# A change to a kernel

A Trainium2 kernel in raw Bass. Each change is traced through the code before it is run; then its result is given, and at the end why.

## The inputs

The reference program's inputs, by name, type and shape:

~~~text
x: float32 [16, 64, 128]
ctx_1024: float32 [16, 64, 128]
mask_BxS2_bk0: bool [16, 64]
L0_attn_x_proj_mu: float32 [128]
L0_attn_xl_w1: float32 [32, 128]
L0_attn_xl_w2: float32 [160, 32]
L0_attn_xl_b2: float32 [160]
L0_attn_x_out_w: float32 [128, 160]
L0_attn_x_bias: float32 [5, 128]
L0_attn_r_w: float32 [64, 128]
L0_attn_w_w1: float32 [64, 128]
L0_attn_w_w2: float32 [64, 64]
L0_attn_w_b: float32 [64]
L0_attn_k_w: float32 [64, 128]
L0_attn_v_w: float32 [128, 128]
L0_attn_g_w: float32 [128, 128]
L0_attn_bonus: float32 [4, 16]
L0_attn_gn_weight: float32 [128]
L0_attn_gn_bias: float32 [128]
L0_attn_o_w: float32 [128, 128]
L0_xattn_W_Q: float32 [128, 128]
L0_xattn_b_Q: float32 [128]
L0_xattn_W_K: float32 [128, 128]
L0_xattn_b_K: float32 [128]
L0_xattn_W_V: float32 [128, 128]
L0_xattn_b_V: float32 [128]
L0_xattn_W_O: float32 [128, 128]
L0_xattn_b_O: float32 [128]
L0_ffn_router_w1: float32 [128, 128]
L0_ffn_router_w2: float32 [128, 16]
L0_ffn_w1: float32 [16, 128, 256]
L0_ffn_w2: float32 [16, 128, 256]
L0_ffn_w3: float32 [16, 256, 128]
~~~

## The kernel

This version passes the check below. Parts that the changes do not touch are left out, as marked.

~~~python
from contextlib import ExitStack
import concourse.bass as bass
from concourse import mybir
F32 = mybir.dt.float32
BF16 = mybir.dt.bfloat16
U8 = mybir.dt.uint8
U32 = mybir.dt.uint32
F32R = mybir.dt.float32r
ALU = mybir.AluOpType
ACT = mybir.ActivationFunctionType
AX_X = mybir.AxisListType.X
P = 128
B, S, D = 16, 64, 128
NPAIR = B // 2
HP = NPAIR // 2
HT = HP * P
NH, DK, DV = 4, 16, 32
XH, XD = 16, 8
R = 32
E, DFF, CAP = 16, 256, 32
EG = 4
EPS = 1e-5
MASKED = -1e30
KRING = 2
WARM0 = 9
WRING = 4
ROWS = [0, 1]
GATHER = [(0, 0), (1, 0), (0, 1), (1, 1)]
GBANK = [2, 3, 4, 5]
GACT = [4] * (NPAIR // 2) + [3] * (NPAIR // 2)
AFTER = [dict(oT=6, proj=7, x2T=6, hr=7, lg=6), dict(oT=4, proj=5, x2T=4, hr=5, lg=7)]
TAIL = [dict(o=0, oT=2, proj=3, x1T=2, q=0), dict(o=7, oT=6, proj=7, x1T=6, q=7)]
TURN = [5] * 13 + [0, 1, 2]
LEVELS = [1, 2, 4, 8, 16, 32]
def decoder_kernel(nc, ap, cols, out):
    with ExitStack() as ctx:
        def sb(name, shape, dt=F32):
            return ctx.enter_context(nc.sbuf_tensor(name, shape, dt))
        def sem(name):
            return ctx.enter_context(nc.semaphore(name))
        def sbuf(stack):
            return lambda name, shape, dt=F32: stack.enter_context(nc.sbuf_tensor(name, shape, dt))
# ... lines 43 to 47 left out
        res = sb("res", [P, 2, HP, D])
        stats = sb("stats", [P, 2, HP, 6])
        mv = sb("mv", [P, 2, HP, 2])
        veps = sb("veps", [P, 2, HP])
        std = sb("std", [P, 2, HP])
        rstd = sb("rstd", [P, 2, HP])
        x1 = sb("x1", [P, 2, HP, D])
        x2 = sb("x2", [P, 2, HP, D])
        x3 = x1
# ... lines 57 to 132 left out
        def const(name):
            pack, rows, at, n = cols[name]
            return {"w0": w0, "wa": wa, "wb": wb, "cb": cb}[pack][0:rows, at:at + n]
        ident = const("ident")
        ps = ctx.enter_context(nc.psum_tensor("ps", [P, 8, 512], F32))
        def bank(hf, i):
            return ps[:, 4 * hf + i, :]
        ld_x, ld_w0, ld_wa, ld_xtm, ld_ctx, ld_wb = [sem(f"ld_x{hf}") for hf in range(2)], sem("ld_w0"), sem("ld_wa"), sem("ld_xtm"), sem("ld_ctx"), sem("ld_wb")
        ld_c, ld_e = sem("ld_c"), [sem(f"ld_e{q}") for q in range(2)]
        stored = sem("stored")
# ... lines 143 to 156 left out
        def _(sp):
            for hf in range(2):
                sp.dma_start(xT[:, 8 * hf:8 * hf + 8].rearrange("p b s -> p (b s)"), ap["xT"][:, HT * hf:HT * hf + HT]).then_inc(ld_x[hf], 16)
            sp.dma_start(ctxT[:].rearrange("p a b s -> p (a b s)"), ap["ctxT"]).then_inc(ld_ctx, 16)
            sp.dma_start(wb[:], ap["wb"]).then_inc(ld_wb, 16)
            sp.dma_start(cb[:], ap["cb"]).then_inc(ld_c, 16)
            sp.dma_start(key_mask[:], ap["key_mask"]).then_inc(ld_c, 16)
            sp.dma_start(x_tm[:], ap["x"].rearrange("(n a) s d -> (a s) n d", a=2)).then_inc(ld_xtm, 16)
            for k in range(E // 2):
                if 2 * k >= WRING:
                    sp.wait_ge(s["wl_done"], 2 * k - WRING + 2)
                at = 2 * k % WRING
                sp.dma_start(ew[:, at:at + 2].rearrange("p e w f -> p (e w f)"), ap["ew"][:, 2 * k * 3 * DFF:(2 * k + 2) * 3 * DFF]).then_inc(ld_e[k % 2], 16)
            for hf in range(2):
                sp.wait_ge(s["x3_done"], hf + 1)
                sp.dma_start(out[8 * hf:8 * hf + 8].rearrange("(n a) s d -> (a s) n d", a=2), x3[:, hf]).then_inc(stored, 16)
            sp.wait_ge(stored, 32)
        def token_delta(engine, hf):
            engine.wait_ge(ld_x[hf], 16)
            bs = slice(8 * hf, 8 * hf + 8)
            engine.tensor_tensor(delta[:, bs, 1:S], xT[:, bs, 0:S - 1], xT[:, bs, 1:S], ALU.subtract).then_inc(delta_done[hf], 1)
            engine.tensor_scalar(delta[:, bs, 0:1], xT[:, bs, 0:1], -1.0, None, ALU.mult).then_inc(delta_done[hf], 1)
        @block.tensor
        def _(pe):
            def stay_warm(n, b):
                for _ in range(n):
                    pe.matmul(ps[:, b, :], zeros[:, 0:P], zeros[:], start=True, stop=True)
# ... lines 184 to 205 left out
            def split(n, hf, w, b, at):
                src = shiftd[:, hf, n, :].rearrange("p (n a s) -> p a n s", a=2, s=S)
                for par in range(2):
                    mm = pe.matmul(bank(hf, b)[64 * par:64 * par + 64, at:at + HP * S], w, src[:, par],
                                   start=True, stop=True)
                return mm
# ... lines 212 to 237 left out
            def gates(hf):
                pe.wait_ge(shifted[hf], 5)
                for n in range(HP):
                    mm = pe.matmul(bank(hf, 0)[:, n * D:(n + 1) * D], shiftd[:, hf, 4, n * P:(n + 1) * P], const("g_wT"),
                                   start=True, stop=True)
                mm.then_inc(s["g_mm"], 1)
            def context_keys(hf):
                if hf == 0:
                    pe.wait_ge(ld_ctx, 16)
                    pe.wait_ge(ld_wb, 16)
                pe.wait_ge(s["expw_done"], hf + 1)
                for g in range(2):
                    for par in range(2):
                        mm = pe.matmul(bank(hf, 1)[64 * par:64 * par + 64, g * 256:(g + 1) * 256], const("W_K")[:, 64 * g:64 * g + 64],
                                       ctxT[:, HP * hf:HP * hf + HP, par, :], start=True, stop=True)
                mm.then_inc(s["kv_mm"], 1)
            def context_values(hf):
                pe.wait_ge(s["gate_done"], hf + 1)
                for b in range(8):
                    for hh in range(2):
                        mm = pe.matmul(bank(hf, 0)[64 * hh:64 * hh + 64, b * 64:b * 64 + 64], ctxT[:, HP * hf + b // 2, b % 2, :],
                                       const("W_V2")[:, hh * 64:hh * 64 + 64], start=True, stop=True)
                mm.then_inc(s["kv_mm"], 1)
# ... lines 261 to 292 left out
            for hf in range(2):
# ... lines 294 to 296 left out
                for q in range(HP):
                    if q % 2 == 1:
                        stay_warm(1, 1)
                    for h in range(NH):
                        for par in range(2):
                            rows = slice(64 * par, 64 * par + 64)
                            mm = pe.matmul(ps[:, TAIL[hf]["o"]][rows, q * D + h * DV:q * D + (h + 1) * DV], attT[rows, hf, q * NH + h, :],
                                           v_tm[rows, hf, q, h * DV:(h + 1) * DV], start=True, stop=True)
                mm.then_inc(s["o_mm"], 1)
            def transposes(b, src, signal):
                for q in range(HP):
                    mm = pe.transpose(ps[:, b, q * P:(q + 1) * P], src[:, q, :], ident)
                mm.then_inc(s[signal], 1)
            def project(hf, b, w):
                for q in range(HP):
                    mm = pe.matmul(ps[:, b, q * P:(q + 1) * P], oT[:, hf, q * P:(q + 1) * P], w, start=True, stop=True)
                mm.then_inc(s["proj_mm"], 1)
            for hf in range(2):
                stay_warm((24, 0)[hf], 1)
                pe.wait_ge(s["gout_done"], hf + 1)
                transposes(TAIL[hf]["oT"], gout[:, hf], "oT_mm")
                stay_warm(3, 1)
                pe.wait_ge(s["oT_done"], hf + 1)
                project(hf, TAIL[hf]["proj"], const("o_wT"))
            for hf in range(2):
                stay_warm((12, 0)[hf], 1)
                pe.wait_ge(s["x1_done"], hf + 1)
                transposes(TAIL[hf]["x1T"], x1[:, hf], "x1T_mm")
            for hf in range(2):
                pe.wait_ge(s["x1T_done"], hf + 1)
                src = xTn[:, hf, :].rearrange("p (n a s) -> p a n s", a=2, s=S)
                for g in range(2):
                    for par in range(2):
                        mm = pe.matmul(ps[64 * par:64 * par + 64, TAIL[hf]["q"], g * 256:(g + 1) * 256], const("W_Q")[:, 64 * g:64 * g + 64],
                                       src[:, par], start=True, stop=True)
                mm.then_inc(s["q_mm"], 1)
            pe.wait_ge(s["vhead_done"], 2)
            N2 = 2 * NPAIR
            def scores(i):
                q, g = i // 2, i % 2
                if i % NPAIR == 0:
                    pe.wait_ge(s["qdiag_done"], i // NPAIR + 1)
                if g == 0:
                    pe.wait_ge(s["khead_done"], q + 1)
                if i >= 2:
                    pe.wait_ge(s["scen_done"], i - 1)
                pe.matmul(ps[:, i % 2, :], qdiag[:, g, q, :], khead[:, g, q % KRING], start=True, stop=False)
                pe.matmul(ps[:, i % 2, :], const("parsel"), mask_row[:, q, None, :].broadcast_to([2, 8, S]),
                          start=False, stop=True).then_inc(s["s_mm"], 1)
            def weigh(i):
                q, g = i // 2, i % 2
                if i >= 2:
                    pe.wait_ge(s["pT_done"], i - 1)
                pe.wait_ge(s["prob_done"], i + 1)
                for c in range(4):
                    mm = pe.transpose(ps[:, 2 + i % 2, c * P:(c + 1) * P], prob[:, i % 2, c * P:(c + 1) * P], ident)
                mm.then_inc(s["pT_mm"], 1)
            def values(i):
                q, g = i // 2, i % 2
                pe.wait_ge(s["pT_done"], i + 1)
                if q >= 2 and g == 0:
                    pe.wait_ge(s["oatt_done"], q - 1)
                o = ps[:, 4 + q % 2, 0:288].rearrange("p (a c x) -> p a c x", a=2, c=8)
                for c in range(4):
                    mm = pe.matmul(o[:, :, 4 * g + c, :], probT[:, i % 2, c, :],
                                   vhead[:, q, :, 4 * g + c].rearrange("p a h x -> p a (h x)"), start=True, stop=True)
                mm.then_inc(s["pv_mm"], 1)
            def turn_outputs(hf):
                pe.wait_ge(s["oatt_done"], HP * hf + HP)
                transposes(AFTER[hf]["oT"], oatt[:, HP * hf:HP * hf + HP].rearrange("p n h d -> p n (h d)"), "oT_mm")
            def project_outputs(hf):
                pe.wait_ge(s["oT_done"], 2 + hf + 1)
                project(hf, AFTER[hf]["proj"], const("W_O"))
            def turn_x2(hf):
                pe.wait_ge(s["x2_done"], hf + 1)
                transposes(AFTER[hf]["x2T"], x2[:, hf], "x2T_mm")
            def router_hidden(hf):
                pe.wait_ge(s["x2T_done"], hf + 1)
                pe.matmul(ps[:, AFTER[hf]["hr"], :], const("router_w1"), xTn[:, hf, :], start=True, stop=True).then_inc(s["hr_mm"], 1)
            def router_logits(hf):
                pe.wait_ge(s["hr_done"], hf + 1)
                for second in range(2):
                    for g in range(4):
                        b = 2 * g + second
                        mm = pe.matmul(ps[2 * E * g:2 * E * g + 2 * E, AFTER[hf]["lg"], 0:S], const("router_w2")[:, (1 - second) * E:(3 - second) * E],
                                       hr[:, hf, b * S:(b + 1) * S], start=(second == 0), stop=(second == 1), skip_group_check=True)
                mm.then_inc(s["lg_mm"], 1)
            for i in range(N2 + 2):
                if i < N2:
                    scores(i)
                if 1 <= i < N2 + 1:
                    if i >= 14:
                        stay_warm(3, 6)
                    weigh(i - 1)
                if i >= 2:
                    values(i - 2)
                if i == 11:
                    turn_outputs(0)
                if i == 12:
# ... lines 396 to 398 left out
                if i == 17:
                    router_hidden(0)
            turn_outputs(1)
            stay_warm(3, 2)
            project_outputs(1)
            router_logits(0)
            stay_warm(18, 2)
            turn_x2(1)
            stay_warm(3, 2)
            router_hidden(1)
            def columns(hf):
                pe.wait_ge(s["lexp_done"], hf + 1)
                pe.wait_ge(s["dwgt_done"], hf + 1)
                b = AFTER[hf]["lg"]
                for eg in range(4):
                    pe.matmul(ps[:, b, 128 + eg * 8:136 + eg * 8], didx[:, hf, EG * eg:EG * eg + EG, :].rearrange("p e j -> p (e j)"),
                              const("bsel8b"), start=True, stop=True)
                    mm = pe.matmul(ps[:, b, 192 + eg * 8:200 + eg * 8], dwgt[:, hf, EG * eg:EG * eg + EG, :].rearrange("p e j -> p (e j)"),
                                   const("bsel8"), start=True, stop=True)
                mm.then_inc(s["col_mm"], 1)
            def row(q):
                if q % HP == 0:
                    pe.wait_ge(s["didx_done"], q // HP + 1)
                if q >= 2:
                    pe.wait_ge(s["pick_done"], q - 1)
                pe.matmul(ps[:, ROWS[q % 2], :], const("bsel")[:, (q % HP) * P:(q % HP + 1) * P],
                          didx[:, q // HP].rearrange("p e j -> p (e j)"), start=True, stop=True).then_inc(s["row_mm"], 1)
            def gather(q):
# ... lines 427 to 430 left out
                for k, (par, part) in enumerate(GATHER):
                    rows = slice(64 * par, 64 * par + 64)
                    if q >= 1:
                        if k < GACT[q - 1]:
                            pe.wait_ge(s["xg_act"], sum(GACT[:q - 1]) + k + 1)
                        else:
                            pe.wait_ge(s["xg_dve"], q - NPAIR // 2)
                    if k == 0:
                        stay_warm(1, GBANK[0])
# ... lines 440 to 462 left out
            pe.wait_ge(s["xg_act"], sum(GACT))
            pe.wait_ge(s["xg_dve"], NPAIR // 2)
            stay_warm(2, 0)
            def three(out_ps, w_at, rhs_h, rhs_l, first, last):
                w_h, w_l = wh[:, w_at[0], w_at[1], w_at[2]], wl[:, w_at[0], w_at[1], w_at[2]]
                pe.matmul(out_ps, w_h, rhs_h, start=first, stop=False)
                pe.matmul(out_ps, w_h, rhs_l, start=False, stop=False)
                return pe.matmul(out_ps, w_l, rhs_h, start=False, stop=last)
            def up(e):
                pe.wait_ge(s["wl_done"], e + 1)
                for f in range(2):
                    fs = slice(f * P, (f + 1) * P)
                    r_h, r_l = (x[:, e].rearrange("p b j -> p (b j)") for x in (xh, xl))
                    if e >= 1:
                        pe.wait_ge(s["sg_done"], 2 * (e - 1) + f + 1)
                    three(ps[:, 2 * f, :], (e % 3, 0, fs), r_h, r_l, True, True).then_inc(s["gate_mm"], 1)
                    if e >= 1:
                        pe.wait_ge(s["hid_done"], 2 * (e - 1) + f + 1)
                    three(ps[:, 2 * f + 1, :], (e % 3, 1, fs), r_h, r_l, True, True).then_inc(s["up_mm"], 1)
            def down(e):
                if e >= 1:
                    pe.wait_ge(s["yT_done"], e)
                for f in range(2):
                    pe.wait_ge(s["hl_done"], 2 * e + f + 1)
                    mm = three(ps[:, 4, :], (e % 3, 2, slice(f * P, (f + 1) * P)), hid_h[:, e % 2, f, :], hid_l[:, e % 2, f, :], f == 0, f == 1)
                mm.then_inc(s["y_mm"], 1)
            def turn(k):
                eg, t = k // 4, k % 4
                pe.wait_ge(s["yT_done"], EG * eg + EG)
                if 1 <= k <= 12:
                    pe.wait_ge(s["y_done"], k)
                for b in range(4):
                    mm = pe.transpose(ps[:, TURN[k], b * P:(b + 1) * P],
                                      yT[:, eg % 2, 4 * t + b].rearrange("p e j -> p (e j)"), ident)
                mm.then_inc(s["yTT_mm"], 1)
            def put(k):
                eg, t = k // 4, k % 4
                if k < 12:
                    pe.wait_ge(s["y_done"], k + 1)
                elif k % 2 == 0:
                    pe.wait_ge(s["y_done"], 13 + (k - 12) // 2)
                else:
                    pe.wait_ge(s["y_act"], 1 + (k - 12) // 2)
                if k == 0:
                    pe.wait_ge(s["pcol_done"], 2)
                if k % 2 == 0:
                    pe.wait_ge(s["place_done"], k // 2 + 1)
                for b in range(4):
                    bb = 4 * t + b
                    q, par = bb // 2, bb % 2
                    mm = pe.matmul(ps[64 * par:64 * par + 64, 6 + q // HP, (q % HP) * D:(q % HP + 1) * D], place[:, eg, bb, :], y[:, k % 4, b, :],
                                   start=(eg == 0 and q % HP == 0), stop=(eg == 3), skip_group_check=True)
                mm.then_inc(s["moe_mm"], 1)
# ... lines 516 to 520 left out
                if e >= 5:
                    turn(e - 5)
                if e >= 1:
                    down(e - 1)
                if e == 1:
                    columns(1)
            for k in range(12, 16):
                turn(k)
            for k in range(11, 16):
                put(k)
        @block.gpsimd
        def _(pool):
            done = [0]
            def link(ins):
                done[0] += 1
                ins.then_inc(pool_chain, 1)
                pool.wait_ge(pool_chain, done[0])
            for t in (kbonus, kdecay):
                pool.memset(t[:], 0.0).then_inc(s["zeroed"], 1)
            pool.memset(minus_half[:], -0.5).then_inc(s["eps_done"], 1)
            pool.memset(eps[:], EPS).then_inc(s["eps_done"], 1)
            token_delta(pool, 1)
            xh = xT[:].rearrange("p (f b) s -> p f (b s)", f=2)
# ... lines 544 to 551 left out
            for lv in range(5):
                n = LEVELS[lv]
                for hf in range(2):
# ... lines 555 to 562 left out
                    tot = total[lv][:, hf].rearrange("p g (b two) -> p g b two", two=2)
                    pool.tensor_tensor(total[lv + 1][:, hf], tot[:, :, :, 0], tot[:, :, :, 1], ALU.mult).then_inc(s["upd_t"], 1)
                    pool.wait_ge(s["upd_t"], 2 * lv + hf + 1)
                    for par in range(2):
# ... lines 567 to 577 left out
            for hf in range(2):
                half_gate = gate_t[:, hf].rearrange("p (q d) -> p q d", d=D)
                pool.wait_ge(s["ghalf_done"], hf + 1)
                pool.tensor_tensor(gate[:, hf].rearrange("p (q d) -> p q d", d=D), half_gate,
                                   const("gnw")[:, None, :].broadcast_to([P, HP, D]), ALU.mult).then_inc(s["gw_done"], 1)
                pool.wait_ge(s["gw_done"], hf + 1)
                pool.tensor_tensor(half_gate, half_gate, const("gnb")[:, None, :].broadcast_to([P, HP, D]), ALU.mult).then_inc(s["gb_done"], 1)
            pool.wait_ge(s["eps_done"], 2)
            def inverse_deviation(k, hf):
                pool.wait_ge(s["veps_done"], 2 * (k - 1) + hf + 1)
                pool.tensor_tensor(rstd[:, hf], veps[:, hf], minus_half[:], ALU.pow).then_inc(s["rstd_done"], 1)
            for hf in range(2):
                pool.wait_ge(s["kc_done"], hf + 1)
                for q in range(HP):
                    if hf == 0 and q == KRING:
                        for h2 in range(2):
                            pool.wait_ge(s["x1T_mm"], h2 + 1)
                            pool.tensor_tensor(x1[:, h2], x1[:, h2], const("b_O")[:, None, :].broadcast_to([P, HP, D]), ALU.add).then_inc(s["x1b_done"], 1)
                    if HP * hf + q >= KRING:
                        pool.wait_ge(s["s_mm"], 2 * (HP * hf + q - KRING) + 2)
                    for g in range(2):
                        kq = kc[:, hf, g, q, None, :].broadcast_to([P, 8, S])
                        mm = pool.tensor_tensor(khead[:, g, q % KRING], kq, const("hm8")[:, :, None].broadcast_to([P, 8, S]), ALU.mult)
                    mm.then_inc(s["khead_done"], 1)
            for hf in range(2):
                inverse_deviation(1, hf)
                pool.wait_ge(s["x2h_done"], hf + 1)
                pool.tensor_tensor(x2l[:, hf], x2[:, hf], x2h[:, hf].bitcast(F32), ALU.subtract).then_inc(s["x2l_done"], 1)
            def rest_of_weights(e):
                pool.wait_ge(s["wh_done"], e + 1)
                pool.tensor_tensor(wl[:, e % 3], ew[:, e % WRING], wh[:, e % 3].bitcast(F32), ALU.subtract).then_inc(s["wl_done"], 1)
            for hf in range(2):
                pool.wait_ge(s["topw_done"], hf + 1)
                pool.tensor_tensor(dwgt[:, hf], topw[:, hf, None, :].broadcast_to([P, E, CAP]),
                                   const("hme")[:, :, None].broadcast_to([P, E, CAP]), ALU.mult).then_inc(s["dwgt_done"], 1)
            for e in range(E):
                rest_of_weights(e)
                if 5 <= e < 13:
                    eg, hf = (e - 5) // 2, (e - 5) % 2
                    pool.wait_ge(s["eq_done"], e - 4)
                    pl = place[:, eg, 8 * hf:8 * hf + 8, :]
                    pool.tensor_tensor(pl, pl, pcol[:, hf, 1, eg, :, None].broadcast_to([P, 8, S]), ALU.mult).then_inc(s["place_done"], 1)
            for hf in range(2):
                inverse_deviation(2, hf)
        @block.scalar
        def _(act):
            done = [0]
            def link(ins):
                done[0] += 1
                ins.then_inc(act_chain, 1)
                act.wait_ge(act_chain, done[0])
# ... lines 629 to 634 left out
            for hf in range(2):
                act.wait_ge(s["mix_mm"], 2 * hf + 1)
                act.activation(mixA[:, hf, :], bank(hf, 1), ACT.Tanh, bias=const("xl_b2")).then_inc(s["mixA_done"], 1)
                act.wait_ge(s["mix_mm"], 2 * hf + 2)
                act.activation(mixB[:, hf, :], bank(hf, 2), ACT.Tanh, bias=const("xl_b24")).then_inc(s["mixB_done"], 1)
            act.wait_ge(ld_wa, 16)
            for hf in range(2):
# ... lines 642 to 660 left out
            def decays(hf):
                act.wait_ge(s["w2_mm"], hf + 1)
                act.activation(expw[:, hf, :], bank(hf, 1)[:, 0:HP * S], ACT.Exp, bias=const("w_b")).then_inc(s["expw_done"], 1)
                act.wait_ge(s["expw_done"], hf + 1)
                for h in range(NH):
                    tt = total[0][:, hf].rearrange("p (q h) s -> p q h s", h=NH)[:, :, h, :]
                    mm = act.activation(tt, expw[:, hf, :].rearrange("p (q s) -> p q s", s=S), ACT.Exp, scale=-1.0)
                mm.then_inc(s["tot_ready"], 1)
# ... lines 669 to 698 left out
            for hf in range(2):
                act.wait_ge(s["gvar_done"], hf + 1)
                act.activation(gstd[:, hf], gvar[:, hf], ACT.Sqrt, bias=eps[:], scale=1.0 / DV).then_inc(s["gstd_done"], 1)
            def copy_T(dst, hf, b, mm_sem, k, done_sem):
                act.wait_ge(s[mm_sem], k)
                act.activation(dst[:, hf, :], ps[:, b, :], ACT.Copy).then_inc(s[done_sem], 1)
            for hf in range(2):
                copy_T(oT, hf, TAIL[hf]["oT"], "oT_mm", hf + 1, "oT_done")
            for hf in range(2):
                act.wait_ge(s["var_done"], hf + 1)
                act.activation(std[:, hf], mv[:, hf, :, 1], ACT.Sqrt, bias=eps[:]).then_inc(s["std_done"], 1)
            for hf in range(2):
                copy_T(xTn, hf, TAIL[hf]["x1T"], "x1T_mm", hf + 1, "x1T_done")
            act.wait_ge(s["const_done"], 1)
            act.wait_ge(s["zeroed"], 4)
            def queries(hf):
                act.wait_ge(s["q_mm"], hf + 1)
                for g in range(2):
                    for par in range(2):
                        rows = slice(64 * par, 64 * par + 64)
                        mm = act.activation(qdiag[rows, g, HP * hf:HP * hf + HP, 64 * par:64 * par + 64],
                                            ps[rows, TAIL[hf]["q"], 256 * g:256 * g + 256].rearrange("p (q s) -> p q s", s=S),
                                            ACT.Identity, bias=bqs[rows, g:g + 1], scale=XD ** -0.5)
                mm.then_inc(s["qdiag_done"], 1)
            queries(0)
            N2 = 2 * NPAIR
            for i in range(N2 + 1):
                if i == 12:
                    copy_T(oT, 0, AFTER[0]["oT"], "oT_mm", 3, "oT_done")
                if i < N2:
# ... lines 729 to 737 left out
                        act.wait_ge(s["pv_mm"], i - 2)
                    act.activation(probT[:, (i - 1) % 2].rearrange("p c q -> p (c q)"), ps[:, 2 + (i - 1) % 2, :], ACT.Copy).then_inc(s["pT_done"], 1)
            def router_tanh(hf):
                act.wait_ge(s["hr_mm"], hf + 1)
                act.activation(hr[:, hf, :], ps[:, AFTER[hf]["hr"], :], ACT.Tanh, scale=0.5).then_inc(s["th_done"], 1)
            def round_x2(hf):
                act.wait_ge(s["x2_done"], hf + 1)
                act.activation(x2h[:, hf], x2[:, hf], ACT.Copy).then_inc(s["x2h_done"], 1)
            def router_exp(hf):
                act.wait_ge(s["lmax_done"], hf + 1)
                act.activation(lexp[:, hf, :], ps[:, AFTER[hf]["lg"], 0:S], ACT.Exp, bias=lmax[:, hf:hf + 1], scale=0.5,
                               accum_out=lsum[:, hf:hf + 1]).then_inc(s["lexp_done"], 1)
            def round_weights(e):
                act.wait_ge(ld_e[e // 2 % 2], 16 * (e // 4 + 1))
                if e >= 3:
                    act.wait_ge(s["y_mm"], e - 2)
                act.activation(wh[:, e % 3], ew[:, e % WRING], ACT.Copy).then_inc(s["wh_done"], 1)
            def gathered(q):
                for k in range(GACT[q]):
                    par, part = GATHER[k]
                    act.wait_ge(s["xg_mm"], 4 * q + k + 1)
                    act.activation((xh, xl)[part][:, :, 2 * q + par, :], ps[:, GBANK[k], :].rearrange("p (e j) -> p e j", e=E),
                                   ACT.Copy).then_inc(s["xg_act"], 1)
# ... lines 761 to 794 left out
            act.wait_ge(s["yTT_mm"], 14)
            act.wait_ge(s["moe_mm"], 10)
            act.activation(y[:, 1].rearrange("p b d -> p (b d)"), ps[:, TURN[13], :], ACT.Copy).then_inc(s["y_act"], 1)
            act.wait_ge(s["yTT_mm"], 16)
            act.wait_ge(s["moe_mm"], 12)
            act.activation(y[:, 3].rearrange("p b d -> p (b d)"), ps[:, TURN[15], :], ACT.Copy).then_inc(s["y_act"], 1)
        @block.vector
        def _(dve):
            done = [0]
            def link(ins):
                done[0] += 1
                ins.then_inc(dve_chain, 1)
                dve.wait_ge(dve_chain, done[0])
# ... lines 808 to 812 left out
            for hf in range(2):
                dve.wait_ge(delta_done[hf], 2)
                dve.scalar_tensor_tensor(lerp[:, hf, :], dh[:, hf], const("mu"), xh[:, hf], ALU.mult, ALU.add).then_inc(s["lerp_done"], 1)
            link(dve.memset(attT[:], 0.0))
            dve.wait_ge(ld_c, 32)
# ... lines 818 to 820 left out
            for n in range(5):
                for hf in range(2):
                    dve.wait_ge(s["x2_mm"], 2 * n + hf + 1)
                    dve.scalar_tensor_tensor(shiftd[:, hf, n, :], bank(hf, slot[n]), const("x_bias")[:, n:n + 1], dh[:, hf],
                                             ALU.add, ALU.mult).then_inc(s["muls_done"], 1)
                dve.wait_ge(s["muls_done"], 2 * n + 1)
                dve.tensor_tensor(shiftd[:, 0, n, :], shiftd[:, 0, n, :], xh[:, 0], ALU.add).then_inc(shifted[0], 1)
            for hf in range(2):
                dve.wait_ge(s["r_mm"], hf + 1)
                rps = bank(hf, 3)[:, 0:HP * S].rearrange("p (q s) -> p q s", s=S)
                dve.tensor_tensor(rdecay[:, hf].rearrange("p (q h) s -> p q h s", h=NH), rps[:, :, None, :].broadcast_to([P, HP, NH, S]),
                                  const("hm4")[:, None, :, None].broadcast_to([P, HP, NH, S]), ALU.mult).then_inc(s["rx_ready"], 1)
            def gate_of(hf):
                dve.wait_ge(s["gate_t_done"], hf + 1)
                dve.scalar_tensor_tensor(gate[:, hf, :], gate_t[:, hf, :], 1.0, bank(hf, 0), ALU.add, ALU.mult).then_inc(s["gate_done"], 1)
            def context_values(hf):
                if hf == 0:
                    dve.wait_ge(pool_chain, 2)
                dve.wait_ge(s["kv_mm"], 2 + hf + 1)
                for hh in range(2):
                    rows = slice(64 * hh, 64 * hh + 64)
                    dst = vhead[rows, HP * hf:HP * hf + HP, :, :, hh, 0:XD].rearrange("p n a c x -> p (n a) c x")
                    mm = dve.tensor_tensor(dst, bank(hf, 0)[rows].rearrange("p (b c x) -> p b c x", c=8, x=XD),
                                           const("b_V")[rows].rearrange("p (c x) -> p c x", c=8)[:, None].broadcast_to([64, 8, 8, XD]), ALU.add)
                mm.then_inc(s["vhead_done"], 1)
            dve.wait_ge(ld_wb, 16)
            masks = const("masks").bitcast(U32).rearrange("p (l n) -> p l n", l=7)
            for step in range(7):
                n = LEVELS[max(step - 1, 0)]
                for hf in range(2):
# ... lines 851 to 853 left out
                    src = bank(hf, 2 + step % 2).rearrange("p (g b n) -> p g b n", g=HP * NH, n=n)
                    dve.copy_predicated(dst, msk, src).then_inc(s["att_done"], 1)
                    if 1 <= step <= 5:
                        lv = step - 1
# ... lines 858 to 864 left out
                        tt = total[lv][:, hf].rearrange("p g (b two) -> p g b two", two=2)[:, :, :, 0]
                        dve.tensor_tensor(rd, rd, tt[:, :, :, None].broadcast_to([P, HP * NH, S // (2 * n), n]), ALU.mult).then_inc(s["upd_r"], 1)
                if step == 2:
                    gate_of(0)
# ... lines 869 to 873 left out
            for hf in range(2):
# ... lines 875 to 877 left out
                dve.scalar_tensor_tensor(gcen[:, hf], gsum[:, hf, :, None].broadcast_to([P, HP * NH, DV]), -1.0 / DV, o,
                                         ALU.mult, ALU.add).then_inc(s["gcen_done"], 1)
            for hf in range(2):
                dve.wait_ge(s["gsq_done"], hf + 1)
                dve.reduce_sum(gvar[:, hf], gsq[:, hf], AX_X).then_inc(s["gvar_done"], 1)
            for hf in range(2):
                dve.wait_ge(s["gw_done"], hf + 1)
                gc = gcen[:, hf].rearrange("p g v -> p (g v)")
                dve.tensor_tensor(gc, gc, gate[:, hf, :], ALU.mult).then_inc(s["gcw_done"], 1)
            for hf in range(2):
                dve.wait_ge(s["gstd_done"], hf + 1)
# ... lines 889 to 895 left out
            def residual(k, hf, b, other):
                link(dve.tensor_tensor(res[:, hf], ps[:, b].rearrange("p (q d) -> p q d", q=HP), other, ALU.add))
                for q in range(HP):
                    mm = dve.bn_stats(stats[:, hf, q, :], res[:, hf, q, :])
                link(mm)
                for q in range(HP):
                    mm = dve.bn_aggr(mv[:, hf, q, :], stats[:, hf, q, :])
                if k == 0:
                    mm.then_inc(s["var_done"], 1)
                    return
                link(mm)
                dve.tensor_scalar(veps[:, hf], mv[:, hf, :, 1], EPS, None, ALU.add).then_inc(s["veps_done"], 1)
            def normalise(k, hf, dst, signal):
                if k == 0:
                    dve.wait_ge(s["std_done"], hf + 1)
                    link(dve.reciprocal(rstd[:, hf], std[:, hf]))
                else:
                    dve.wait_ge(s["rstd_done"], 2 * (k - 1) + hf + 1)
                for q in range(HP):
                    mm = dve.tensor_scalar(dst[:, hf, q, :], res[:, hf, q, :], mv[:, hf, q, 0:1], rstd[:, hf, q:q + 1],
                                           ALU.subtract, ALU.mult)
                mm.then_inc(s[signal], 1)
            dve.wait_ge(ld_xtm, 16)
            for hf in range(2):
                dve.wait_ge(s["proj_mm"], hf + 1)
                residual(0, hf, TAIL[hf]["proj"], x_tm[:, HP * hf:HP * hf + HP, :])
            for hf in range(2):
                normalise(0, hf, x1, "x1_done")
            def divide(q):
                dve.wait_ge(s["pv_mm"], 2 * q + 2)
                for par in range(2):
                    rows = slice(64 * par, 64 * par + 64)
                    o = ps[rows, 4 + q % 2, 144 * par:144 * par + 144].rearrange("p (h x) -> p h x", x=XD + 1)
                    mm = dve.reciprocal(oden[rows, q % 2], o[:, :, XD])
                link(mm)
                for par in range(2):
                    rows = slice(64 * par, 64 * par + 64)
                    o = ps[rows, 4 + q % 2, 144 * par:144 * par + 144].rearrange("p (h x) -> p h x", x=XD + 1)
                    mm = dve.tensor_tensor(oatt[rows, q], o[:, :, 0:XD], oden[rows, q % 2, :, None].broadcast_to([64, XH, XD]), ALU.mult)
                mm.then_inc(s["oatt_done"], 1)
            def residual_x1(hf):
                dve.wait_ge(s["proj_mm"], 2 + hf + 1)
                dve.wait_ge(s["x1b_done"], hf + 1)
                residual(1, hf, AFTER[hf]["proj"], x1[:, hf])
            for i in range(2 * NPAIR):
# ... lines 941 to 945 left out
                if i >= 2:
                    dve.wait_ge(s["prob_done"], i - 1)
                dve.tensor_tensor(scen[:, i % 2], sc, smax[:, i % 2, :, None].broadcast_to([P, 8, S]), ALU.subtract).then_inc(s["scen_done"], 1)
                if i >= 4 and i % 2 == 0:
                    divide(i // 2 - 2)
# ... lines 951 to 954 left out
            def router_gate(hf):
                dve.wait_ge(s["th_done"], hf + 1)
                dve.scalar_tensor_tensor(hr[:, hf, :], hr[:, hf, :], 1.0, ps[:, AFTER[hf]["hr"], :], ALU.add, ALU.mult).then_inc(s["hr_done"], 1)
            def router_max(hf):
                dve.wait_ge(s["lg_mm"], hf + 1)
                link(dve.tensor_reduce(lmax[:, hf:hf + 1], ps[:, AFTER[hf]["lg"], 0:S], AX_X, ALU.max))
                dve.tensor_scalar(lmax[:, hf:hf + 1], lmax[:, hf:hf + 1], -0.5, None, ALU.mult).then_inc(s["lmax_done"], 1)
            def router_softmax(hf):
                dve.wait_ge(s["lexp_done"], hf + 1)
                link(dve.reciprocal(lrec[:, hf:hf + 1], lsum[:, hf:hf + 1]))
                link(dve.tensor_scalar(pr[:, hf, 0], lexp[:, hf, :], lrec[:, hf:hf + 1], None, ALU.mult))
            def best_eight(hf, k):
                k8 = slice(8 * k, 8 * k + 8)
                link(dve.max(topv[:, hf, k8], pr[:, hf, k % 2]))
                link(dve.max_index(topi[:, hf, k8], topv[:, hf, k8], pr[:, hf, k % 2]))
                if k < CAP // 8 - 1:
                    link(dve.match_replace(pr[:, hf, (k + 1) % 2], topv[:, hf, k8], pr[:, hf, k % 2], -1.0))
            def positions(hf):
                link(dve.tensor_copy(topf[:, hf], topi[:, hf]))
                dve.tensor_tensor(didx[:, hf], topf[:, hf, None, :].broadcast_to([P, E, CAP]),
                                  const("hme")[:, :, None].broadcast_to([P, E, CAP]), ALU.mult).then_inc(s["didx_done"], 1)
            def weight_sum(hf):
                return dve.reduce_sum(tsum[:, hf:hf + 1], topv[:, hf], AX_X)
            def weight_sum_guard(hf):
                return dve.tensor_scalar(tsum[:, hf:hf + 1], tsum[:, hf:hf + 1], 1e-9, None, ALU.add)
            def weight_sum_inverse(hf):
                return dve.reciprocal(tsum[:, hf:hf + 1], tsum[:, hf:hf + 1])
            def normalised_weights(hf):
                dve.tensor_scalar(topw[:, hf], topv[:, hf], tsum[:, hf:hf + 1], None, ALU.mult).then_inc(s["topw_done"], 1)
            def columns(hf):
                dve.wait_ge(s["col_mm"], hf + 1)
                dve.tensor_copy(pcol[:, hf].rearrange("p a g b -> p a (g b)"),
                                ps[:, AFTER[hf]["lg"], 128:256].rearrange("p (a x) -> p a x", a=2)[:, :, 0:32]).then_inc(s["pcol_done"], 1)
            def gathered(q):
                par, part = GATHER[3]
                dve.wait_ge(s["xg_mm"], 4 * q + 4)
                dve.tensor_copy((xh, xl)[part][:, :, 2 * q + par, :], ps[:, GBANK[3], :].rearrange("p (e j) -> p e j", e=E)).then_inc(s["xg_dve"], 1)
            def make_pick(q):
                dve.wait_ge(s["row_mm"], q + 1)
                if q >= 2:
                    dve.wait_ge(s["xg_mm"], 4 * (q - 1))
                dve.tensor_scalar(pick[:, q % 2, :], ps[:, ROWS[q % 2], :], const("tcol"), None, ALU.is_equal).then_inc(s["pick_done"], 1)
# ... lines 997 to 1031 left out
            def copy_y(k):
                dve.wait_ge(s["yTT_mm"], k + 1)
                if k >= 4:
                    dve.wait_ge(s["moe_mm"], k - 3)
                dve.tensor_copy(y[:, k % 4].rearrange("p b d -> p (b d)"), ps[:, TURN[k], :]).then_inc(s["y_done"], 1)
            for e in range(E):
                for f in range(2):
                    dve.wait_ge(s["sg_done"], 2 * e + f + 1)
                    dve.wait_ge(s["up_mm"], 2 * e + f + 1)
                    if e >= 1:
                        dve.wait_ge(s["hl_done"], 2 * (e - 1) + f + 1)
                    dve.tensor_tensor(hid[:, f, :], sg[:, f, :], ps[:, 2 * f + 1, :], ALU.mult).then_inc(s["hid_done"], 1)
                for f in range(2):
                    dve.wait_ge(s["hh_done"], 2 * e + f + 1)
                    dve.tensor_tensor(hid_l[:, e % 2, f, :], hid[:, f, :], hid_h[:, e % 2, f, :].bitcast(F32), ALU.subtract).then_inc(s["hl_done"], 1)
                if e == 2:
                    for hf in range(2):
# ... lines 1049 to 1064 left out
def kernel(**inputs):
# ... lines 1066 to 1071 left out
    def put(pack, name, a):
        a = np.asarray(a)
        a = a.reshape(a.shape[0], -1)
        full = np.zeros((P, a.shape[1]), a.dtype)
        full[:a.shape[0]] = a
        cols[name] = (pack, a.shape[0], sum(x.shape[1] for x in packs[pack]), a.shape[1])
        packs[pack].append(full)
# ... lines 1079 to 1112 left out
    put("wb", "b_Q", np.tile(i["xattn_b_Q"].reshape(2, 64), (1, 2)).T)
    put("wb", "b_K", np.tile(i["xattn_b_K"].reshape(2, 64), (1, 2)).T)
# ... lines 1115 to 1133 left out
        src = tok[:, None]
# ... lines 1135 to 1151 left out
    ap = {k: nc.dram_tensor("in_" + k, v.shape, mybir.dt.from_np(v.dtype), kind="ExternalInput").ap() for k, v in arrays.items()}
    out = nc.dram_tensor("out_0", (B, S, D), F32, kind="ExternalOutput").ap()
# ... lines 1154 to 1157 left out
~~~

## The check

Each version is built for the chip and then run in the instruction-level simulator with its race detector on. The run must end, and the outputs must be finite and agree with the reference within bounds. A version can fail by a data race, a semaphore race, a deadlock, NaN or inf, wrong values, a read of memory that it has not written, or a refusal by the build. The simulator fills memory that was never written with NaN and refuses most reads of bytes that still belong to an earlier tile.

## Change 1, to the kernel above

~~~diff
--- before.py
+++ after.py
@@ -167,10 +167,11 @@
                     sp.wait_ge(s["wl_done"], 2 * k - WRING + 2)
                 at = 2 * k % WRING
                 sp.dma_start(ew[:, at:at + 2].rearrange("p e w f -> p (e w f)"), ap["ew"][:, 2 * k * 3 * DFF:(2 * k + 2) * 3 * DFF]).then_inc(ld_e[k % 2], 16)
-            for hf in range(2):
-                sp.wait_ge(s["x3_done"], hf + 1)
-                sp.dma_start(out[8 * hf:8 * hf + 8].rearrange("(n a) s d -> (a s) n d", a=2), x3[:, hf]).then_inc(stored, 16)
-            sp.wait_ge(stored, 32)
+            for u in range(4):
+                sp.wait_ge(s["x3_done"], 2 * u + 2)
+                sp.dma_start(out[4 * u:4 * u + 4].rearrange("(n a) s d -> (a s) n d", a=2),
+                             x3[:, u // 2, 2 * (u % 2):2 * (u % 2) + 2]).then_inc(stored, 16)
+            sp.wait_ge(stored, 64)
         def token_delta(engine, hf):
             engine.wait_ge(ld_x[hf], 16)
             bs = slice(8 * hf, 8 * hf + 8)
@@ -303,8 +304,10 @@
                             mm = pe.matmul(ps[:, TAIL[hf]["o"]][rows, q * D + h * DV:q * D + (h + 1) * DV], attT[rows, hf, q * NH + h, :],
                                            v_tm[rows, hf, q, h * DV:(h + 1) * DV], start=True, stop=True)
                 mm.then_inc(s["o_mm"], 1)
-            def transposes(b, src, signal):
+            def transposes(b, src, signal, pairs_of=None, before=0):
                 for q in range(HP):
+                    if pairs_of:
+                        pe.wait_ge(s[pairs_of], before + q + 1)
                     mm = pe.transpose(ps[:, b, q * P:(q + 1) * P], src[:, q, :], ident)
                 mm.then_inc(s[signal], 1)
             def project(hf, b, w):
@@ -320,8 +323,7 @@
                 project(hf, TAIL[hf]["proj"], const("o_wT"))
             for hf in range(2):
                 stay_warm((12, 0)[hf], 1)
-                pe.wait_ge(s["x1_done"], hf + 1)
-                transposes(TAIL[hf]["x1T"], x1[:, hf], "x1T_mm")
+                transposes(TAIL[hf]["x1T"], x1[:, hf], "x1T_mm", "x1_done", HP * hf)
             for hf in range(2):
                 pe.wait_ge(s["x1T_done"], hf + 1)
                 src = xTn[:, hf, :].rearrange("p (n a s) -> p a n s", a=2, s=S)
@@ -334,8 +336,8 @@
             N2 = 2 * NPAIR
             def scores(i):
                 q, g = i // 2, i % 2
-                if i % NPAIR == 0:
-                    pe.wait_ge(s["qdiag_done"], i // NPAIR + 1)
+                if i % NPAIR < 2:
+                    pe.wait_ge(s["qdiag_done"], 2 * (i // NPAIR) + g + 1)
                 if g == 0:
                     pe.wait_ge(s["khead_done"], q + 1)
                 if i >= 2:
@@ -368,8 +370,7 @@
                 pe.wait_ge(s["oT_done"], 2 + hf + 1)
                 project(hf, AFTER[hf]["proj"], const("W_O"))
             def turn_x2(hf):
-                pe.wait_ge(s["x2_done"], hf + 1)
-                transposes(AFTER[hf]["x2T"], x2[:, hf], "x2T_mm")
+                transposes(AFTER[hf]["x2T"], x2[:, hf], "x2T_mm", "x2_done", HP * hf)
             def router_hidden(hf):
                 pe.wait_ge(s["x2T_done"], hf + 1)
                 pe.matmul(ps[:, AFTER[hf]["hr"], :], const("router_w1"), xTn[:, hf, :], start=True, stop=True).then_inc(s["hr_mm"], 1)
@@ -386,7 +387,7 @@
                     scores(i)
                 if 1 <= i < N2 + 1:
                     if i >= 14:
-                        stay_warm(3, 6)
+                        stay_warm(2, 6)
                     weigh(i - 1)
                 if i >= 2:
                     values(i - 2)
@@ -402,7 +403,7 @@
             stay_warm(3, 2)
             project_outputs(1)
             router_logits(0)
-            stay_warm(18, 2)
+            stay_warm(15, 2)
             turn_x2(1)
             stay_warm(3, 2)
             router_hidden(1)
@@ -524,10 +525,15 @@
                     down(e - 1)
                 if e == 1:
                     columns(1)
-            for k in range(12, 16):
-                turn(k)
-            for k in range(11, 16):
-                put(k)
+            put(11)
+            turn(12)
+            turn(13)
+            put(12)
+            turn(14)
+            put(13)
+            turn(15)
+            put(14)
+            put(15)
         @block.gpsimd
         def _(pool):
             done = [0]
@@ -583,8 +589,8 @@
                 pool.wait_ge(s["gw_done"], hf + 1)
                 pool.tensor_tensor(half_gate, half_gate, const("gnb")[:, None, :].broadcast_to([P, HP, D]), ALU.mult).then_inc(s["gb_done"], 1)
             pool.wait_ge(s["eps_done"], 2)
-            def inverse_deviation(k, hf):
-                pool.wait_ge(s["veps_done"], 2 * (k - 1) + hf + 1)
+            def inverse_deviation(hf):
+                pool.wait_ge(s["veps_done"], hf + 1)
                 pool.tensor_tensor(rstd[:, hf], veps[:, hf], minus_half[:], ALU.pow).then_inc(s["rstd_done"], 1)
             for hf in range(2):
                 pool.wait_ge(s["kc_done"], hf + 1)
@@ -600,7 +606,7 @@
                         mm = pool.tensor_tensor(khead[:, g, q % KRING], kq, const("hm8")[:, :, None].broadcast_to([P, 8, S]), ALU.mult)
                     mm.then_inc(s["khead_done"], 1)
             for hf in range(2):
-                inverse_deviation(1, hf)
+                inverse_deviation(hf)
                 pool.wait_ge(s["x2h_done"], hf + 1)
                 pool.tensor_tensor(x2l[:, hf], x2[:, hf], x2h[:, hf].bitcast(F32), ALU.subtract).then_inc(s["x2l_done"], 1)
             def rest_of_weights(e):
@@ -617,8 +623,6 @@
                     pool.wait_ge(s["eq_done"], e - 4)
                     pl = place[:, eg, 8 * hf:8 * hf + 8, :]
                     pool.tensor_tensor(pl, pl, pcol[:, hf, 1, eg, :, None].broadcast_to([P, 8, S]), ALU.mult).then_inc(s["place_done"], 1)
-            for hf in range(2):
-                inverse_deviation(2, hf)
         @block.scalar
         def _(act):
             done = [0]
@@ -704,9 +708,11 @@
                 act.activation(dst[:, hf, :], ps[:, b, :], ACT.Copy).then_inc(s[done_sem], 1)
             for hf in range(2):
                 copy_T(oT, hf, TAIL[hf]["oT"], "oT_mm", hf + 1, "oT_done")
-            for hf in range(2):
-                act.wait_ge(s["var_done"], hf + 1)
+            def deviation(k, hf):
+                act.wait_ge(s["var_done"], k + hf + 1)
                 act.activation(std[:, hf], mv[:, hf, :, 1], ACT.Sqrt, bias=eps[:]).then_inc(s["std_done"], 1)
+            for hf in range(2):
+                deviation(0, hf)
             for hf in range(2):
                 copy_T(xTn, hf, TAIL[hf]["x1T"], "x1T_mm", hf + 1, "x1T_done")
             act.wait_ge(s["const_done"], 1)
@@ -719,7 +725,7 @@
                         mm = act.activation(qdiag[rows, g, HP * hf:HP * hf + HP, 64 * par:64 * par + 64],
                                             ps[rows, TAIL[hf]["q"], 256 * g:256 * g + 256].rearrange("p (q s) -> p q s", s=S),
                                             ACT.Identity, bias=bqs[rows, g:g + 1], scale=XD ** -0.5)
-                mm.then_inc(s["qdiag_done"], 1)
+                    mm.then_inc(s["qdiag_done"], 1)
             queries(0)
             N2 = 2 * NPAIR
             for i in range(N2 + 1):
@@ -741,7 +747,7 @@
                 act.wait_ge(s["hr_mm"], hf + 1)
                 act.activation(hr[:, hf, :], ps[:, AFTER[hf]["hr"], :], ACT.Tanh, scale=0.5).then_inc(s["th_done"], 1)
             def round_x2(hf):
-                act.wait_ge(s["x2_done"], hf + 1)
+                act.wait_ge(s["x2_done"], HP * hf + HP)
                 act.activation(x2h[:, hf], x2[:, hf], ACT.Copy).then_inc(s["x2h_done"], 1)
             def router_exp(hf):
                 act.wait_ge(s["lmax_done"], hf + 1)
@@ -798,6 +804,8 @@
             act.wait_ge(s["yTT_mm"], 16)
             act.wait_ge(s["moe_mm"], 12)
             act.activation(y[:, 3].rearrange("p b d -> p (b d)"), ps[:, TURN[15], :], ACT.Copy).then_inc(s["y_act"], 1)
+            for hf in range(2):
+                deviation(2, hf)
         @block.vector
         def _(dve):
             done = [0]
@@ -900,21 +908,20 @@
                 link(mm)
                 for q in range(HP):
                     mm = dve.bn_aggr(mv[:, hf, q, :], stats[:, hf, q, :])
-                if k == 0:
+                if k != 1:
                     mm.then_inc(s["var_done"], 1)
                     return
                 link(mm)
                 dve.tensor_scalar(veps[:, hf], mv[:, hf, :, 1], EPS, None, ALU.add).then_inc(s["veps_done"], 1)
             def normalise(k, hf, dst, signal):
-                if k == 0:
-                    dve.wait_ge(s["std_done"], hf + 1)
+                if k != 1:
+                    dve.wait_ge(s["std_done"], k + hf + 1)
                     link(dve.reciprocal(rstd[:, hf], std[:, hf]))
                 else:
-                    dve.wait_ge(s["rstd_done"], 2 * (k - 1) + hf + 1)
+                    dve.wait_ge(s["rstd_done"], hf + 1)
                 for q in range(HP):
-                    mm = dve.tensor_scalar(dst[:, hf, q, :], res[:, hf, q, :], mv[:, hf, q, 0:1], rstd[:, hf, q:q + 1],
-                                           ALU.subtract, ALU.mult)
-                mm.then_inc(s[signal], 1)
+                    dve.tensor_scalar(dst[:, hf, q, :], res[:, hf, q, :], mv[:, hf, q, 0:1], rstd[:, hf, q:q + 1],
+                                      ALU.subtract, ALU.mult).then_inc(s[signal], 1)
             dve.wait_ge(ld_xtm, 16)
             for hf in range(2):
                 dve.wait_ge(s["proj_mm"], hf + 1)
~~~

### Trace

1. The diff, in order.
- sp store: four DMAs of two pairs each, waiting on `x3_done` at 2, 4, 6, 8, with `stored` reaching 64.
- `transposes`: optional wait per pair. The x1 and x2 callers pass `x1_done`/`x2_done` with base `HP * hf`.
- `scores`: `qdiag_done` is waited on per group g.
- Warm-up counts change (3 to 2 on bank 6, 18 to 15 on bank 2).
- PE tail: `put(11..15)` is interleaved with `turn(12..15)`.
- pool: `inverse_deviation` keeps only the k=1 use.
- act: `deviation(k, hf)` is also run for k=2; `queries` increments `qdiag_done` once per g; `round_x2` waits on 4 or 8.
- dve: `residual` and `normalise` treat k=2 like k=0; `normalise` increments its signal per pair.

2. Stores. `normalise` gives four increments per half, all on the DVE and in loop order. For u=0 the wait is 2, meaning q=0,1 of half 0; the source is `x3[:, 0, 0:2]` and the destination `out[0:4]`. For u=1 the wait is 4, with q=2,3 and `out[4:8]`. For u=3 the wait is 8, with `x3[:, 1, 2:4]` and `out[12:16]`. Each shape is 128 x 2 x 128 on both sides, and 4 x 16 = 64 matches the last wait. Consistent.

3. Per-pair transposes. For half 0 the waits are 1,2,3,4; for half 1 they are 5,6,7,8. Each transpose reads `src[:, q, :]`, already written by increment q+1 of that half, while the DVE may be writing another q. The x1T banks 2 and 6 last held oT, and `project` follows `oT_done`, so ACT has finished reading them. The Pool update of `x1` in place waits on `x1T_mm` of the half, which comes after all four transposes. `round_x2` reads the whole half and waits on 4 or 8. Closed for the printed waiters.

4. `qdiag_done` counts. `queries(0)` now gives 1 after g=0 and 2 after g=1; half 1 gives 3 and 4. `scores(0)` waits on 1, `scores(1)` on 2, `scores(8)` on 2*1+0+1 = 3, `scores(9)` on 4. The operand `qdiag[:, g, q, :]` is therefore complete for each group: both `par` activations precede the increment in ACT's queue, which is strict FIFO by the Trainium skill's PSUM page. The operand side is covered.

5. The old wait also covered the PSUM source of `queries`. Does the new one? `TAIL[0]` has `q=0`, so the query matmuls for half 0 fill bank 0: g=0 in columns 0:256, g=1 in columns 256:512. ACT reads `ps[rows, TAIL[hf]["q"], 256 * g:256 * g + 256]`. `scores(0)` writes `ps[:, i % 2, :]` with i=0, which is bank 0, all 512 columns, `start=True`. Before the change `qdiag_done` ≥ 1 came after all four activations. Now it comes after the two of g=0, and the two of g=1 still have to read columns 256:512 of bank 0.

6. Could another PE wait before `scores(0)` order those two reads?
- `vhead_done` ≥ 2 is a DVE increment from `context_values`, whose printed waits are on `kv_mm` and `pool_chain`, neither set by `queries`.
- `khead_done` ≥ 1 comes from Pool after `kc_done` ≥ 1. The increment of `kc_done` is in left-out lines. For it to close the gap it would have to sit behind ACT's g=1 reads. The printed `queries` makes no such increment, and after `queries(0)` ACT goes straight into the attention loop. The added increment on g=1 is waited on by PE only in `scores(1)`, which follows `scores(0)`.
- `if i >= 2` skips `scen_done` for i=0.

No printed line orders the g=1 reads before the matmul of `scores(0)`. The matmul overwrites the second group's queries and also touches the bank while ACT reads it. The Trainium skill's PSUM page names two engines on one bank and quadrant as a collision, even at disjoint columns. The two ACT reads directly follow the increment that releases PE, so the window is open unless `khead_done` happens to arrive late.

7. Half 1. `TAIL[1]["q"]` is 7, and `scores(8)` writes bank 0, `scores(9)` bank 1. The early release at 3 does not touch bank 7. The next printed writer of bank 7 is `project(0, 7, ...)`, whose call lies in or after the left-out lines near i=12, after `scores(9)` has waited on 4. The half 1 reads are ordered; only half 0 is exposed.

8. Deviations. `var_done` reaches 2 from k=0 and 4 from k=2; `deviation(2, hf)` waits on 3 and 4, and `normalise(2, hf)` waits for `std_done` at 3 and 4. ACT's last two copies release `put(13)` and `put(15)` before it waits there, so no cycle forms with the final residual. `std` was read by the DVE reciprocal of k=0, which is linked, before the later `var_done` increments. The RAW on `rstd` is closed by `link(dve.reciprocal(...))`. Pool's remaining waits on `veps_done` are 1 and 2, matching the two k=1 increments. The final residual calls are in left-out lines.

9. PE tail. `put(11)` needs `y_done` 12, whose copy needs `yTT_mm` 12 and `moe_mm` 8, both earlier. `turn(12)` on bank 5 waits on `y_done` 12. `turn(13)` uses bank 0 after `yT_done` 16, which follows the last `hl_done`, so the FFN reads of banks 0 to 3 are finished. `put(12)` needs `y_done` 13, from the copy of `turn(12)`. `put(13)` needs `y_act` 1, which needs `yTT_mm` 14 and `moe_mm` 10: present. `put(14)` needs the copy of `turn(14)`, already queued; its DVE copy is left out. `put(15)` needs `y_act` 2, from `yTT_mm` 16 and `moe_mm` 12: present. No cycle in the printed lines.

10. Weighing. The store split, the counts, the deviations and the tail close on printed lines. The finding is in steps 5 and 6: `scores(0)` can write PSUM bank 0 while ACT's g=1 query activations still read it, with no semaphore between them. It comes before any output is stored. Wrong scores could follow, but the unordered accesses are met first. The forecast is a data race on bank 0; the remaining doubt is the left-out `kc_done` line.

Verdict before the run: it fails with a data race (chance of passing: 4 in 100).

### Result

The version failed with a data race.

~~~text
PsumBankConflict: PSUM bank conflict (core 0): PE WRITE(ps) and the earlier Activation READ(ps) both use PSUM bank 0, partitions 0-31, and nothing orders them: the earlier instruction is Activation instruction #57 and engine PE is only synchronized with Activation instructions through #56.
Prior Instruction I-1827 : ACT Activation out=[dt.float32@qdiag_set+1024:[[2048, 64], [128, 4], [1, 64]]] in=[dt.float32@ps_set+256:[[4096, 64], [1, 256]], dt.float32@bqs_set+1:[[2, 64], [1, 1]], 0.3535533905932738, 0] func=ActivationFunctionType.Identity 
Current Instruction I-477 :  PE Matmult wait:S[khead_done]>=1 out=[dt.float32@ps_set:[[4096, 128], [1, 512]]] in=[dt.float32@khead_set:[[2048, 128], [1, 512]], dt.float32@qdiag_set:[[2048, 128], [1, 128]]] start_tensor_calc=True stop_tensor_calc=False tile_size=(128, 128) tile_position=(0, 0) 
~~~

## Trying a fix

Steps 5 and 6 found this. Activation #57, `I-1827`, is the second g=1 read (`ps_set+256`, `bqs_set+1`); `I-477` is the first matmul of `scores(0)`. PE knows ACT only through #56. `scores(0)` must wait for `qdiag_done` 2; step 7 clears half 1's bank 7.

~~~diff
--- before.py
+++ after.py
@@ -338,5 +338,5 @@
                 q, g = i // 2, i % 2
                 if i % NPAIR < 2:
-                    pe.wait_ge(s["qdiag_done"], 2 * (i // NPAIR) + g + 1)
+                    pe.wait_ge(s["qdiag_done"], max(2, 2 * (i // NPAIR) + g + 1))
                 if g == 0:
                     pe.wait_ge(s["khead_done"], q + 1)
~~~

The waits of `scores` at i = 0, 1, 8 and 9 become 2, 2, 3 and 4. Count 2 follows all four activations of `queries(0)`, so bank 0 is free before `scores(0)`. ACT reaches that count without needing any score, so no cycle arises. The remaining risk is a second fault hidden by the early stop: a left-out waiter on `x1_done`, `x2_done` or `x3_done`, or the left-out final residual calls. The printed counts agree, so a pass is likely. Chance of passing: 87 in 100.

The patched version passed the check.

The pass confirms that waiting for `qdiag_done` 2 in `scores(0)` orders all four reads of bank 0 first, so the patch cures the fault; the patched version was not run on a chip. The cause misnames one read: "the second g=1 read" is the first, par=0, since its address has no partition offset. Given up is the overlap of `scores(0)` with the g=1 activations. Half 1 keeps its per-group waits. No hunk was tested alone.

## Why change 1 failed

The message reports the PE write and the ACT read in bank 0, partitions 0-31, with nothing that orders them. The Trainium skill's PSUM page gives the rule: two engines in one bank and quadrant at once collide, even at disjoint columns. Here the columns overlap as well. Before the change, the single `qdiag_done` increment after all four activations protected these reads. A chip would be exposed to a collision error and to overwritten g=1 queries whenever the timing overlaps (not run).

The trace in hindsight. The verdict before the run was right, and steps 5 and 6 decided it. Step 6 left open whether `kc_done`, in left-out lines, might order the reads; the message shows that it does not, since PE lacks that order despite its `khead_done` wait. Steps 7 and 8 rested partly on left-out calls, and step 9 on a left-out copy for `put(14)`. The patched version passed, so the simulator found no fault there, nor in the store split, the deviations or the interleaved tail.

To carry over. When a completion count is split so that a consumer starts after the first part, check also what the old count released: here the PSUM bank being read for the later part, which the consumer itself overwrites.
